# A change to a kernel

A Trainium2 kernel in raw Bass. Each change is traced through the code before it is run; then its result is given, and at the end why.

## The inputs

From the reference program:

~~~python
kernel_name = 'mk_audio_tower_d2_tok_audfeat1024_r4_da7015'
~~~

The reference program's inputs, by name, type and shape:

~~~text
x: float32 [64, 125, 256]
L0_tok_q: float32 [4, 256]
L0_tok_Wk: float32 [256, 256]
L0_tok_Wv: float32 [256, 256]
L0_attn_W_w: float32 [768, 256]
L0_attn_W_b: float32 [768]
L0_attn_proj_w: float32 [256, 256]
L0_attn_proj_b: float32 [256]
L0_attn_ln_g: float32 [256]
L0_attn_ln_b: float32 [256]
L0_attn_rpb: float32 [1023, 16]
L0_ffn_ln_gamma: float32 [256]
L0_ffn_ln_beta: float32 [256]
L0_ffn_router_w: float32 [256, 8]
L0_ffn_gate_up_w: float32 [8, 256, 2048]
L0_ffn_down_w: float32 [8, 1024, 256]
L0_ffn_shared_gate_up_w: float32 [256, 512]
L0_ffn_shared_down_w: float32 [256, 256]
L1_attn_norm_w: float32 [256]
L1_attn_v_w: float32 [256, 256]
L1_attn_v_b: float32 [256]
L1_attn_mx_w: float32 [896, 256]
L1_attn_mx_b: float32 [896]
L1_attn_h_w: float32 [256, 256]
L1_attn_h_b: float32 [256]
L1_attn_gamma: float32 [2, 128]
L1_attn_beta: float32 [2, 128]
L1_attn_alpha_rb: float32 [1, 128]
L1_attn_beta_rb: float32 [1, 128]
L1_attn_xproj_w: float32 [48, 256]
L1_attn_dt_w: float32 [256, 16]
L1_attn_dt_b: float32 [256]
L1_attn_A_log: float32 [256, 16]
L1_attn_D_p: float32 [256]
L1_ffn_ln1_g: float32 [256]
L1_ffn_ln1_b: float32 [256]
L1_ffn_ln2_g: float32 [256]
L1_ffn_ln2_b: float32 [256]
L1_ffn_w_qkv: float32 [256, 768]
L1_ffn_w_o: float32 [256, 256]
L1_ffn_w_gate: float32 [256, 8]
L1_ffn_w1: float32 [8, 256, 1024]
L1_ffn_b1: float32 [8, 1024]
L1_ffn_w2: float32 [8, 1024, 256]
L1_ffn_b2: float32 [8, 256]
~~~

## The kernel

This version passes the check below. Parts that the changes do not touch are left out, as marked.

~~~python
from contextlib import ExitStack
import numpy as np
import concourse.bass as bass
from concourse import mybir
F32 = mybir.dt.float32
U32 = mybir.dt.uint32
I32 = mybir.dt.int32
ALU = mybir.AluOpType
ACT = mybir.ActivationFunctionType
AX = mybir.AxisListType
P = 128
D = 256
KD = D // P
CLIPS, FRAMES, WIN = 64, 125, 8
S = 16
TOK = CLIPS * S
T = TOK // P
HALF = TOK // 2
HT = T // 2
POOL_HEADS = 4
H, HD = 16, 16
G = 4
E = 8
F = 1024
FB = F // P
FS = 256
Z = 128
NS = 16
DTR = 16
EPS = 1e-5
NEG = -1e30
TOP = 2
STEPS = TOP * TOK // P + E - 1
assert STEPS % 2 == 1
def layout(sizes):
    at, out = 0, {}
    for name, n in sizes:
        out[name] = (at, at + n)
        at += n
    return out, at
TOK_PACK, TOK_N = layout([("wk", KD * D), ("q", KD * POOL_HEADS), ("wv", KD * D), ("ident", P), ("tri", P), ("ones", P), ("steps", STEPS)])
L0_PACK, L0_N = layout([
    ("wq", KD * 512), ("wk", KD * 512), ("wv", KD * D), ("wo", KD * D), ("bq", G), ("bk", G),
    ("rel", H * 32), ("mask32", 32), ("ln_g", D), ("ln_b", D), ("gamma", KD), ("beta", KD),
    ("router", KD * E), ("sgu", KD * 2 * FS), ("sdn", FS // P * D), ("iota", E)])
GA_PACK, GA_N = layout([
# ... lines 47 to 49 left out
L1_PACK, L1_N = layout([
    ("wq", KD * 512), ("wk", KD * 512), ("wv", KD * D), ("wo", KD * D), ("g1", KD), ("b1", KD),
    ("g2", KD), ("b2", KD), ("router", KD * E), ("eb1", E * FB), ("eb2", D)])
ROW_PACK, ROW_N = layout([
    ("one", P), ("wv", D), ("wo", D), ("v", D), ("u", D), ("hx", D), ("h", D)])
def tower(nc, x, tok_w, l0_w, ga_w, l1_w, rows_w, moe0_gu, moe0_dn, moe1_up, moe1_dn, out, sorted_x, sorted_y):
    ctx = ExitStack()
    with ctx:
        def sb(name, cols, rows=P, dt=F32):
            return ctx.enter_context(nc.sbuf_tensor(name, [rows, cols], dt))
        def sem(name):
            return ctx.enter_context(nc.semaphore(name))
# ... lines 62 to 76 left out
        ssum = sb("ssum", 2 * H)
        tsc = sb("tsc", 2 * WIN * POOL_HEADS)
        tmx = sb("tmx", 2 * POOL_HEADS)
        tsum = sb("tsum", 2 * POOL_HEADS)
# ... lines 81 to 88 left out
        both = sb("both", T * E)
# ... lines 90 to 104 left out
        def rows3(a):
            return a[:, 0:T * D].rearrange("p (t d) -> p t d", t=T)
# ... lines 107 to 112 left out
        BUFS = (2, 3)
# ... lines 114 to 138 left out
        xwT = fm[:, 0:4096].rearrange("p (b w n) -> p b w n", b=2, w=2 * WIN)
        plT = fm[:, 4096:4608].rearrange("p (b k n) -> p b k n", b=2, k=KD)
        pooled = fm[:, 4608:5120].rearrange("p (b d) -> p b d", b=2)
        scan4 = fm[:, :].rearrange("p (a k n) -> p a k n", a=4, k=KD)
        dA, dBu, hs, hC = scan4[:, 0], scan4[:, 1], scan4[:, 2], scan4[:, 3]
# ... lines 144 to 151 left out
        xd = sb("xd", TOK, rows=48)
        def part(tensor, where, name, k=None, rows=P):
            a, b = where[name]
            ap = tensor[0:rows, a:b]
            return ap.rearrange("p (k n) -> p k n", k=k) if k else ap
        ident = part(tok_c, TOK_PACK, "ident")
        w0 = {n: part(l0_c, L0_PACK, n, k) for n, k in (
            ("wq", KD), ("wk", KD), ("wv", KD), ("wo", KD), ("bq", None), ("bk", None), ("mask32", None),
            ("ln_g", None), ("ln_b", None), ("gamma", None), ("beta", None), ("router", KD), ("sgu", KD),
            ("sdn", FS // P), ("iota", None))}
        rel = part(l0_c, L0_PACK, "rel").rearrange("p (h c) -> p h c", c=32)
        w1 = {n: part(l0_c, L1_PACK, n, k) for n, k in (
            ("wq", KD), ("wk", KD), ("wv", KD), ("wo", KD), ("g1", None), ("b1", None), ("g2", None),
            ("b2", None), ("router", KD), ("eb1", E))}
        eb2 = part(l0_c, L1_PACK, "eb2", rows=32)
# ... lines 167 to 174 left out
        ps = ctx.enter_context(nc.psum_tensor("ps", [P, 8, 512], F32))
# ... lines 176 to 180 left out
        qk_sum, qk_ready = sem("qk_sum"), sem("qk_ready")
        xw_turned, xw_copied, tok_scored, tok_shift = (sem(n) for n in ("xw_turned", "xw_copied", "tok_scored", "tok_shift"))
        tok_exp, tok_pooled, pool_turned, pool_copied = (sem(n) for n in ("tok_exp", "tok_pooled", "pool_turned", "pool_copied"))
        tok_out, h_ready, h_shifted = sem("tok_out"), sem("h_ready"), sem("h_shifted")
        var_ready, rstd_ready, normed, turned, cols_ready = (sem(n) for n in ("var_ready", "rstd_ready", "normed", "turned", "cols_ready"))
        qv_filled, qv_taken, k_filled, k_taken = (sem(n) for n in ("qv_filled", "qv_taken", "k_filled", "k_taken"))
# ... lines 187 to 215 left out
        XG_PARTS = ((0, 2), (2, 8), (8, STEPS + 1))
        NORM_SCALE = {1: (w0["gamma"], w0["beta"]), 2: (ga["norm"], None), 3: (w1["g1"], w1["b1"]), 4: (w1["g2"], w1["b2"])}
        @block.sync
        def _(sp):
            W = ((gu_w, moe0_gu), (up_w, moe1_up))
            def load_expert(n, e, b):
                sbuf, dram = W[n]
                dn = (moe0_dn, moe1_dn)[n]
                ix = bass.ds(e, 1)
                sp.dma_start(sbuf[:, b], dram[ix].rearrange("o p k f -> p (o k) f")).then_inc(expert_in[b], 16)
                sp.dma_start(dn_w[n][:, b], dn[ix].rearrange("o p f d -> p (o f) d")).then_inc(expert_in[b], 16)
            def loaded(n, b, count):
                sp.wait_ge(expert_in[b], count * 32 + (E // BUFS[0] * 32 if n and b < BUFS[0] else 0))
                sp.sem_inc(moe["expert_ready"], 1)
            def first_experts(n):
                if n == 1:
                    sp.wait_ge(moe["y_filled"], STEPS + 1)
                for b in range(BUFS[n]):
                    load_expert(n, b, b)
                for b in range(BUFS[n]):
                    loaded(n, b, 1)
# ... lines 237 to 241 left out
                def follow(e, b, count):
                    end = sp.value_load(ends[0:1, bass.ds(e, 1)], min_val=0, max_val=STEPS)
                    sp.wait_ge(moe["y_filled"], n * (STEPS + 1) + (end + 1))
                    load_expert(n, e + BUFS[n], b)
                    loaded(n, b, count)
# ... lines 247 to 259 left out
            for n in range(2):
                sp.dma_start(sorted_x[n].rearrange("(s p) d -> p s d", p=P),
                             zero[:, :].unsqueeze(1).to_broadcast([P, STEPS + 1, D])).then_inc(zeroed, 16)
            sp.wait_ge(tok_pooled, T)
            first_experts(0)
            serve_experts(0)
# ... lines 266 to 273 left out
            sp.wait_ge(out_done, 32)
        @block.tensor
        def _(pe):
            def mm(o, a, b, start, stop_, **kw):
                return nc.tensor.matmul(o, a, b, start=start, stop=stop_, **kw)
            def turn_cols(n):
                src = xh if n == 0 else ya
                for half in range(2):
                    pe.wait_ge(normed, n * T + HT * (half + 1))
                    for k in range(KD):
                        for i in range(HT):
                            last = nc.tensor.transpose(ps[:, 2 * half + k, P * i:P * i + P],
                                                       src[:, HT * half + i, P * k:P * k + P], ident)
                        last.then_inc(turned, 1)
            def project(n, w, bias):
                jd, ja = n * 16, n * 8
                for half in range(2):
# ... lines 291 to 305 left out
                    for t in range(HT * half, HT * half + HT):
                        pe.wait_ge(qv_taken, jd - 1)
                        o = ps[:, 4 + jd % 2, 0:D]
                        for k in range(KD):
                            last = mm(o, xc[:, k, P * t:P * t + P], w["wv"][:, k, :], k == 0, k == 1 and not bias)
                        if bias:
                            last = mm(o, row["one"], row["wv"], False, True)
                        last.then_inc(qv_filled, 1)
                        jd += 1
            def attend(n, w, bias):
                pe.wait_ge(qv_taken, 16 * (n + 1))
                pe.wait_ge(k_taken, 8 * (n + 1))
                b0 = n * T
                def scores(t):
                    if t >= 1:
                        pe.wait_ge(score_taken, b0 + t)
                    for m in range(G):
                        for g in range(G):
                            for j in range(G):
                                tok = slice(P * t + 32 * g, P * t + 32 * g + 32)
                                c = 32 * m
                                last = mm(ps[32 * g:32 * g + 32, j, c:c + 32], qc[32 * j:32 * j + 32, m, tok],
                                          kc[32 * j:32 * j + 32, m, tok], True, True)
                    last.then_inc(scored, 1)
                def mix(t):
                    pe.wait_ge(probs_ready, b0 + t + 1)
                    if t >= 2:
                        pe.wait_ge(mix_copied, b0 + t - 1)
                    for hh in range(H):
                        for g in range(G):
                            c = HD * hh
                            q = slice(32 * g, 32 * g + 32)
                            last = mm(ps[q, 4 + t % 2, c:c + HD], pT[q, t % 2, (hh % G) * G + hh // G, :],
                                      v[q, t, HD * hh:HD * hh + HD], True, True)
                    last.then_inc(mixed, 1)
                def turn_mix(t):
                    pe.wait_ge(mix_copied, b0 + t + 1)
                    if t >= 1:
                        pe.wait_ge(mixT_copied, b0 + t)
                    for k in range(KD):
                        last = nc.tensor.transpose(ps[:, 6, P * k:P * k + P], ya[:, t, P * k:P * k + P], ident)
                    last.then_inc(mix_turned, 1)
                def out_proj(t):
                    pe.wait_ge(mixT_copied, b0 + t + 1)
                    if t >= 1:
                        pe.wait_ge(resid_ready, b0 + t)
                    o = ps[:, 7, 0:D]
                    for k in range(KD):
                        last = mm(o, oT[:, t % 2, k, :], w["wo"][:, k, :], k == 0, k == 1 and not bias)
                    if bias:
                        last = mm(o, row["one"], row["wo"], False, True)
                    last.then_inc(projected, 1)
                for i in range(T + 4):
                    if i < T:
                        scores(i)
                    if 2 <= i <= T + 1:
                        mix(i - 2)
                    if 3 <= i <= T + 2:
                        turn_mix(i - 3)
                    if i >= 4:
                        out_proj(i - 4)
            def route(n, w):
                pe.wait_ge(cols_ready, (1, 4)[n] * 4 + 4)
                for t in range(T):
                    for k in range(KD):
                        last = mm(ps[:, 4, E * t:E * t + E], xc[:, k, P * t:P * t + P], w["router"][:, k, :], k == 0, k == 1)
                last.then_inc(routed, 1)
            def rank(n):
                pe.wait_ge(both_ready, n + 1)
                o = ps[:, 5, 0:T * E]
                for j in range(1, T):
                    mm(o[:, j * E:], ones, both[:, 0:(T - j) * E], j == 1, False, skip_group_check=True)
                mm(o, part(tok_c, TOK_PACK, "tri"), both[:, :], False, True, skip_group_check=True)
                for t in range(T):
                    last = mm(ps[:, 6, 0:E], ones, both[:, t * E:(t + 1) * E], t == 0, t == T - 1)
                last.then_inc(ranked, 1)
            def experts(n):
                w_in = (gu_w, up_w)[n]
                def turn_x(s, b):
                    pe.wait_ge(moe["xg_now_ready"], n * (STEPS + 1) + (s + 1))
                    for k in range(KD):
                        last = nc.tensor.transpose(ps[:, 6, P * k:P * k + P], xg_now[:, b, P * k:P * k + P], ident)
                    last.then_inc(moe["xg_turned"], 1)
                def hidden(s, b, first):
# ... lines 390 to 403 left out
                def turn_hidden(s, j, first):
                    pe.wait_ge(moe["hid_ready"], n * 2 * STEPS + (s * 2 + (j + 1)))
                    if not first:
                        pe.wait_ge(moe["hidT_ready"], n * 2 * STEPS + (s * 2 + (j - 1)))
                    for i in range(4):
                        last = nc.tensor.transpose(ps[:, 4 + j, P * i:P * i + P], hid[:, j, P * i:P * i + P], ident)
                    last.then_inc(moe["hid_turned"], 1)
                def down(s, b):
                    buf = pe.value_load(step_b[0:1, bass.ds(s, 1)], min_val=0, max_val=BUFS[n] - 1)
                    pe.wait_ge(moe["hidT_ready"], n * 2 * STEPS + (s * 2 + 2))
                    pe.wait_ge(moe["y_taken"], n * (STEPS + 1) + (s + 1))
                    w = dn_w[n][:, bass.ds(buf, 1)]
                    for f in range(FB):
                        last = mm(ps[:, 7, 0:D], hidT[:, b, f, :], w[:, :, f, :].rearrange("p o d -> p (o d)"), f == 0, f == FB - 1)
                    last.then_inc(moe["y_filled"], 1)
                pe.wait_ge(slots_ready, n + 1)
                pe.sem_inc(moe["y_filled"], 1)
                turn_x(0, 0)
                hidden(0, 0, True)
                turn_hidden(0, 0, True)
                turn_x(1, 1)
                turn_hidden(0, 1, True)
                with pe.Fori(0, STEPS // 2) as it:
                    for u in range(2):
                        s, b = it * 2 + (u + 1), (u + 1) % 2
                        hidden(s, b, False)
                        turn_hidden(s, 0, False)
                        turn_x(s + 1, 1 - b)
                        down(it * 2 + u, 1 - b)
                        turn_hidden(s, 1, False)
                down(STEPS - 1, (STEPS - 1) % 2)
            pe.wait_ge(w_tok, 16)
            ones = part(tok_c, TOK_PACK, "ones")
            wk = part(tok_c, TOK_PACK, "wk", KD)
            qh = part(tok_c, TOK_PACK, "q", KD)
            wv = part(tok_c, TOK_PACK, "wv", KD)
            for m in range(KD):
                for k in range(KD):
                    last = mm(ps[:, 7, POOL_HEADS * m:POOL_HEADS * m + POOL_HEADS], wk[:, k, P * m:P * m + P], qh[:, k, :], k == 0, k == 1)
            last.then_inc(qk_sum, 1)
            for i in range(T + 2):
                if i < T:
                    pe.wait_ge(x_in[i], 16)
                    for b in range(4):
                        if i >= 1:
                            pe.wait_ge(xw_copied, 4 * (i - 1) + b + 1)
                        for c in range(4):
                            w, k = 2 * b + c // 2, c % 2
                            last = nc.tensor.transpose(ps[:, b, P * c:P * c + P], frames[:, i, w, P * k:P * k + P], ident)
                        last.then_inc(xw_turned, 1)
                if i >= 2:
                    t = i - 2
                    pe.wait_ge(tok_pooled, t + 1)
                    if t >= 1:
                        pe.wait_ge(pool_copied, t)
                    for k in range(KD):
                        last = nc.tensor.transpose(ps[:, 5, P * k:P * k + P], pooled[:, t % 2, P * k:P * k + P], ident)
                    last.then_inc(pool_turned, 1)
                if i < T:
                    if i == 0:
                        pe.wait_ge(qk_ready, 1)
                    pe.wait_ge(xw_copied, 4 * (i + 1))
                    if i >= 1:
                        pe.wait_ge(tok_shift, i)
                    for w in range(WIN):
                        for k in range(KD):
                            last = mm(ps[:, 4, POOL_HEADS * w:POOL_HEADS * w + POOL_HEADS], xwT[:, i % 2, 2 * w + k, :],
                                      qk[:, POOL_HEADS * k:POOL_HEADS * k + POOL_HEADS], k == 0, k == 1)
                    last.then_inc(tok_scored, 1)
                if i >= 2:
                    t = i - 2
                    pe.wait_ge(pool_copied, t + 1)
                    if t >= 2:
                        pe.wait_ge(h_ready, t - 1)
                    for k in range(KD):
                        last = mm(ps[:, 6, D * (t % 2):D * (t % 2) + D], plT[:, t % 2, k, :], wv[:, k, :], k == 0, k == 1)
                    last.then_inc(tok_out, 1)
            pe.wait_ge(w_l0, 32)
            turn_cols(0)
            project(0, w0, True)
            attend(0, w0, True)
            turn_cols(1)
            route(0, w0)
            rank(0)
            for half in range(2):
                tok = slice(HALF * half, HALF * half + HALF)
                for fb in range(FS // P):
                    n = 2 * half + fb
                    if n >= 2:
                        pe.wait_ge(sh_hid, n - 1)
                    for part_, bank in ((0, n % 2), (1, 2 + n % 2)):
                        for k in range(KD):
                            c = FS * part_ + P * fb
                            if n < 2 and k == 0 and part_ == 0:
                                pe.wait_ge(cols_ready, 8)
                            last = mm(ps[:, bank, :], w0["sgu"][:, k, c:c + P], xc[:, k, tok], k == 0, k == 1)
                    last.then_inc(sh_filled, 1)
                for fb in range(FS // P):
                    pe.wait_ge(sh_hid, 2 * half + fb + 1)
                    if half == 0 and fb == 0:
                        pe.wait_ge(slots_ready, 1)
                    for i in range(HT):
                        o = ps[:, 4 + 2 * half + i // 2, D * (i % 2):D * (i % 2) + D]
                        last = mm(o, hid[:, fb, P * i:P * i + P], w0["sdn"][:, fb, :], fb == 0 and i % 2 == 0,
                                  fb == FS // P - 1, skip_group_check=True)
                last.then_inc(sh_down, 1)
            pe.wait_ge(sh_added, T)
            experts(0)
            turn_cols(2)
            pe.wait_ge(w_ga, 16)
            pe.wait_ge(cols_ready, 12)
# ... lines 515 to 531 left out
            def sum_states(n):
                for dk in range(KD):
                    pe.wait_ge(c_used, KD * n + dk + 1)
                    for half in range(2):
                        last = mm(ps[:, 2 * dk + half, :], ident, hC[:, dk, HALF * half:HALF * half + HALF],
                                  n == 0, n == NS - 1, skip_group_check=True)
                    last.then_inc(y_summed, 1)
            for n in range(NS):
                for r, bank, used, full in ((DTR + n, 4, b_used, b_spread), (DTR + NS + n, 6, c_used, c_spread)):
                    if n >= 1:
                        pe.wait_ge(used, KD * n)
                    for half in range(2):
                        last = mm(ps[:, bank + half, :], ident[0:48, r:r + 1].to_broadcast([48, P]),
                                  xd[:, HALF * half:HALF * half + HALF], True, True)
                    last.then_inc(full, 1)
# ... lines 547 to 574 left out
            for i in range(T + 3):
# ... lines 576 to 580 left out
                if 1 <= i <= T:
                    t = i - 1
                    pe.wait_ge(g_probs, t + 1)
                    if t >= 2:
                        pe.wait_ge(g_copied, t - 1)
                    nc.tensor.transpose(ps[:, 2 + t % 2, 0:P], gsc[:, t % 2, :], ident).then_inc(g_turned, 1)
                if 2 <= i <= T + 1:
                    t = i - 2
# ... lines 589 to 616 left out
            for t in range(T):
                bank = 4 + t // 4
                last = nc.tensor.transpose(ps[0:E, bank, P * (t % 4):P * (t % 4) + P], comb[:, E * t:E * t + E], ident)
            last.then_inc(comb_turned, 1)
            pe.wait_ge(comb_copied, 2)
# ... lines 622 to 626 left out
        def _(act):
            steps = [0]
            def link(ins):
                steps[0] += 1
                ins.then_inc(act_step, 1)
                act.wait_ge(act_step, steps[0])
            def take_cols(n):
                for half in range(2):
                    for k in range(KD):
                        act.wait_ge(turned, n * 4 + 2 * half + k + 1)
                        o = xc[:, k, HALF * half:HALF * half + HALF]
                        if n == 0:
                            a = nc.scalar.copy(o, ps[:, 2 * half + k, :])
                        else:
                            g, b = NORM_SCALE[n]
                            a = nc.scalar.activation(o, ps[:, 2 * half + k, :], ACT.Identity, scale=g[:, k:k + 1],
                                                     bias=0.0 if b is None else b[:, k:k + 1])
                        a.then_inc(cols_ready, 1)
            def attend(n, w, bias):
                b0 = n * T
                for j in range(2 * G):
                    half, m = j // G, j % G
                    act.wait_ge(k_filled, n * 8 + j + 1)
                    nc.scalar.activation(kc[:, m, HALF * half:HALF * half + HALF], ps[:, 6 + j % 2, :], ACT.Identity,
                                         bias=w["bk"][:, m:m + 1] if bias else 0.0).then_inc(k_taken, 1)
                for i in range(T + 3):
                    if i < T:
                        act.wait_ge(shifted, b0 + i + 1)
                        nc.scalar.activation(sc[:, i % 2], sc[:, i % 2], ACT.Exp).then_inc(exped, 1)
                    if 2 <= i <= T + 1:
                        t = i - 2
                        act.wait_ge(mixed, b0 + t + 1)
                        nc.scalar.copy(ya[:, t, :], ps[:, 4 + t % 2, 0:D]).then_inc(mix_copied, 1)
                    if i >= 3:
                        t = i - 3
                        act.wait_ge(mix_turned, b0 + t + 1)
                        if t >= 2:
                            act.wait_ge(projected, b0 + t - 1)
                        nc.scalar.copy(oT[:, t % 2].rearrange("p k n -> p (k n)"), ps[:, 6, 0:D]).then_inc(mixT_copied, 1)
            def route(n):
                act.wait_ge(top_diff, n + 1)
                nc.scalar.activation(wgt[:, 0:T], wgt[:, 2 * T:3 * T], ACT.Exp).then_inc(top_exp, 1)
            def experts(n):
                def take_x(s, b, first):
                    act.wait_ge(moe["xg_turned"], n * (STEPS + 1) + (s + 1))
                    if not first:
                        act.wait_ge(moe["gu_filled"], n * 2 * STEPS + (s * 2 - 2))
                    g, shift = NORM_SCALE[(1, 4)[n]]
                    for k in range(KD):
                        last = nc.scalar.activation(xgT[:, b, k, :], ps[:, 6, P * k:P * k + P], ACT.Identity,
                                                    scale=g[:, k:k + 1], bias=shift[:, k:k + 1])
                    last.then_inc(moe["xgT_ready"], 1)
                def bias_now(s, b):
                    e = act.value_load(step_e[0:1, bass.ds(s, 1)], min_val=0, max_val=E - 1)
                    nc.scalar.copy(eb_now[:, b * FB:b * FB + FB], w1["eb1"].rearrange("p e f -> p (e f)")[:, bass.ds(e * FB, FB)]).then_inc(moe["bias_now_ready"], 1)
                def act_on(s, j, first):
                    act.wait_ge(moe["clipped"], s * 2 + (j + 1))
                    if not first:
                        act.wait_ge(moe["hid_ready"], n * 2 * STEPS + (s * 2 + (j - 1)))
                    nc.scalar.activation(gact[:, j], gclip[:, j], ACT.Silu).then_inc(moe["silued"], 1)
# ... lines 687 to 697 left out
                                                    bias=eb_now[:, b * FB + 4 * j + i:b * FB + 4 * j + i + 1])
                    last.then_inc(moe["hidT_ready"], 1)
                def store(s):
                    act.wait_ge(moe["y_taken"], n * (STEPS + 1) + (s + 2))
                    act.dma_start(sorted_y[n].rearrange("(s p) d -> p s d", p=P)[:, bass.ds(s, 1), :],
                                  y_all[:, bass.ds(s, 1), :]).then_inc(moe["y_stored"], 16)
                take_x(0, 0, True)
                if n == 1:
                    bias_now(0, 0)
                for j in range(2):
                    if n == 0:
                        act_on(0, j, True)
                take_hidden(0, 0, 0, True)
                take_x(1, 1, True)
                take_hidden(0, 1, 0, True)
                with act.Fori(0, STEPS // 2) as it:
                    for u in range(2):
                        s, b = it * 2 + (u + 1), (u + 1) % 2
                        if n == 1:
                            bias_now(s, b)
                        for j in range(2):
                            if n == 0:
                                act_on(s, j, False)
                        take_hidden(s, 0, b, False)
                        take_x(s + 1, 1 - b, False)
                        take_hidden(s, 1, b, False)
                        store(it * 2 + u)
                store(STEPS - 1)
            for t in range(T + 2):
                if t < T:
                    for b in range(4):
                        act.wait_ge(xw_turned, 4 * t + b + 1)
                        if t >= 2 and b == 0:
                            act.wait_ge(tok_scored, t - 1)
                        nc.scalar.copy(xwT[:, t % 2, 4 * b:4 * b + 4].rearrange("p w n -> p (w n)"), ps[:, b, :]).then_inc(xw_copied, 1)
                if t >= 2:
                    i = t - 2
                    act.wait_ge(pool_turned, i + 1)
                    if i >= 2:
                        act.wait_ge(tok_out, i - 1)
                    nc.scalar.copy(plT[:, i % 2].rearrange("p k n -> p (k n)"), ps[:, 5, 0:D]).then_inc(pool_copied, 1)
                if t < T:
                    act.wait_ge(tok_shift, t + 1)
                    a = tsc[:, 32 * (t % 2):32 * (t % 2) + 32]
                    nc.scalar.activation(a, a, ACT.Exp, scale=1.0 / 16).then_inc(tok_exp, 1)
            take_cols(0)
            attend(0, w0, True)
            take_cols(1)
            route(0)
            for n in range(4):
                act.wait_ge(sh_clipped, n + 1)
                nc.scalar.activation(gact[:, n % 2], gclip[:, n % 2], ACT.Silu).then_inc(sh_act, 1)
            act.wait_ge(sh_hid, 4)
            experts(0)
            act.wait_ge(w_ga, 16)
            take_cols(2)
            for half in range(2):
                act.wait_ge(xd_filled, half + 1)
                nc.scalar.copy(xd[:, HALF * half:HALF * half + HALF], ps[0:48, 6 + half, :]).then_inc(xd_copied, 1)
            for j in range(4):
                act.wait_ge(dt_filled, j + 1)
                last = nc.scalar.activation(fm[:, HALF * j:HALF * j + HALF], ps[:, j, :], ACT.Abs, bias=ga["dtb"][:, j // 2:j // 2 + 1])
                last.then_inc(dt_abs, 1)
            act.wait_ge(dt_abs, 4)
            link(nc.scalar.activation(fm[:, 0:2 * TOK], fm[:, 0:2 * TOK], ACT.Exp, scale=-1.0))
            nc.scalar.activation(fm[:, 2 * TOK:4 * TOK], fm[:, 0:2 * TOK], ACT.Ln, bias=1.0).then_inc(dt_log, 1)
            nc.scalar.activation(avec[:, :], ga["A"], ACT.Exp).then_inc(a_exp, 1)
            for t in range(T):
                act.wait_ge(gv_filled, t + 1)
                nc.scalar.activation(v[:, t, :], ps[:, 4 + t % 2, 0:D], ACT.Silu).then_inc(gv_done, 1)
            act.wait_ge(a_ready, 1)
            act.wait_ge(dtu_ready, 1)
            for n in range(NS):
                for dk in range(KD):
                    if n >= 1:
                        act.wait_ge(scanned, KD * (n - 1) + dk + 1)
                    later = "p (b s) -> p b s"
                    nc.scalar.activation(dA[:, dk, :].rearrange(later, s=S)[:, :, 1:S], dt[:, dk, :].rearrange(later, s=S)[:, :, 1:S], ACT.Exp,
                                         scale=avec[:, NS * dk + n:NS * dk + n + 1]).then_inc(decay, 1)
            act.wait_ge(y_ready, 4)
            nc.scalar.activation(mxT.rearrange("p k n -> p (k n)"), ypre.rearrange("p k n -> p (k n)"), ACT.Silu).then_inc(mx_ready, 1)
# ... lines 779 to 787 left out
            for i in range(T + 3):
                if i < T:
                    act.wait_ge(g_shifted, i + 1)
                    nc.scalar.activation(gsc[:, i % 2], gsc[:, i % 2], ACT.Exp, bias=smx[:, i % 2:i % 2 + 1],
                                         accum_out=ssum[:, i % 2:i % 2 + 1]).then_inc(g_exped, 1)
                if 1 <= i <= T:
# ... lines 794 to 816 left out
            def rstd(*halves):
                ve3, rs3, half3 = (a[:, :].rearrange("p (c t) -> p c t", c=2) for a in (ve, rs, neghalf))
                for half in halves:
                    r = slice(HT * half, HT * half + HT)
                    norms[0] += 1
                    pool.wait_ge(var_ready, norms[0])
                    nc.gpsimd.tensor_tensor(rs3[:, :, r], ve3[:, :, r], half3[:, :, r], ALU.pow).then_inc(rstd_ready, 1)
            def dispatch(n):
                pool.wait_ge(zeroed, 32)
                pool.wait_ge(slots_ready, n + 1)
                for t in range(T):
                    for c in range(TOP):
                        pool.indirect_dma_start(sorted_x[n], bass.IndirectOffsetOnAxis(slot[:, c * T + t:c * T + t + 1], 0),
                                                ya[:, t, :], None).then_inc(moe["scattered"], 16)
                pool.wait_ge(moe["y_stored"], n * 16 * STEPS + (16 * STEPS))
                for t in range(T):
                    for c in range(TOP):
                        pool.indirect_dma_start(yg[:, c, t, :], None, sorted_y[n],
                                                bass.IndirectOffsetOnAxis(slot[:, c * T + t:c * T + t + 1], 0)).then_inc(gathered[t // 2], 16)
# ... lines 836 to 845 left out
        def _(dve):
            steps = [0]
            def link(ins):
                steps[0] += 1
                ins.then_inc(dve_step, 1)
                dve.wait_ge(dve_step, steps[0])
# ... lines 852 to 855 left out
            def row_stats(src, t):
                nc.vector.bn_stats(stat3[:, t, :], src[:, t, :]).then_inc(stats_done, 1)
            def rstd(half):
                r = slice(HT * half, HT * half + HT)
                norms[0] += 1
                dve.wait_ge(stats_done, HT * norms[0])
                for t in range(HT * half, HT * half + HT):
                    last = nc.vector.bn_aggr(mv3[:, t, :], stat3[:, t, :])
                link(last)
                nc.vector.tensor_scalar(ve3[:, 0, r], mv3[:, r, 1], EPS, None, ALU.add)
                nc.vector.tensor_scalar(ve3[:, 1, r], mv3[:, r, 1], 1.0 + EPS, EPS * EPS, ALU.mult, ALU.add).then_inc(var_ready, 1)
                dve.wait_ge(rstd_ready, norms[0])
            def norm_to(o, src, which, half, signal=None):
                for t in range(HT * half, HT * half + HT):
                    last = nc.vector.tensor_scalar(o[:, t, :], src[:, t, :], mv3[:, t, 0:1], rs[:, T * which + t:T * which + t + 1],
                                                   ALU.subtract, ALU.mult)
                    if signal:
                        last.then_inc(signal, 1)
            def attend(n, w, bias, finish):
                b0 = n * T
                jd = n * 16
                scale = 1.0 / 16 if bias else HD ** -0.5
                for half in range(2):
                    for m in range(G):
                        dve.wait_ge(qv_filled, jd + 1)
                        nc.vector.tensor_scalar(qc[:, m, HALF * half:HALF * half + HALF], ps[:, 4 + jd % 2, :],
                                                w["bq"][:, m:m + 1] if bias else 0.0, scale, ALU.add, ALU.mult).then_inc(qv_taken, 1)
                        jd += 1
                    for t in range(HT * half, HT * half + HT):
                        dve.wait_ge(qv_filled, jd + 1)
                        nc.vector.tensor_copy(v[:, t, :], ps[:, 4 + jd % 2, 0:D]).then_inc(qv_taken, 1)
                        jd += 1
                if bias:
                    link(nc.vector.tensor_tensor(rel, rel, mask32[:, :].unsqueeze(1).to_broadcast([P, H, 32]), ALU.add))
                for i in range(T + 5):
                    if i >= 5:
                        t = i - 5
                        dve.wait_ge(projected, b0 + t + 1)
                        nc.vector.tensor_tensor(ub[:, t, :], ps[:, 7, 0:D], xh[:, t, :], ALU.add).then_inc(resid_ready, 1)
                        dve.wait_ge(resid_ready, b0 + t + 1)
                        row_stats(ub, t)
                    if i < T:
                        t = i
                        dve.wait_ge(scored, b0 + t + 1)
                        if t >= 2:
                            dve.wait_ge(probs_ready, b0 + t - 1)
                        add = (rel.rearrange("p (j m) c -> p j m c", j=G) if bias
                               else mask32[:, :].unsqueeze(1).unsqueeze(1).to_broadcast([P, G, G, 32]))
                        nc.vector.tensor_tensor(sc[:, t % 2].rearrange("p (j m) c -> p j m c", j=G),
                                                ps[:, 0:G, 0:P].rearrange("p j (m c) -> p j m c", m=G), add, ALU.add).then_inc(score_taken, 1)
                        dve.wait_ge(score_taken, b0 + t + 1)
                        mx = smx[:, H * (t % 2):H * (t % 2) + H]
                        link(nc.vector.tensor_reduce(mx, sc[:, t % 2], AX.X, ALU.max))
                        nc.vector.tensor_tensor(sc[:, t % 2], sc[:, t % 2], mx.unsqueeze(2).to_broadcast([P, H, 32]),
                                                ALU.subtract).then_inc(shifted, 1)
                    if 1 <= i <= T:
                        t = i - 1
                        dve.wait_ge(exped, b0 + t + 1)
                        sm = ssum[:, H * (t % 2):H * (t % 2) + H]
                        link(nc.vector.tensor_reduce(sm, sc[:, t % 2], AX.X, ALU.add))
                        link(nc.vector.reciprocal(sm, sm))
                        link(nc.vector.tensor_tensor(sc[:, t % 2], sc[:, t % 2], sm.unsqueeze(2).to_broadcast([P, H, 32]), ALU.mult))
                        if t >= 2:
                            dve.wait_ge(mixed, b0 + t - 1)
                        nc.vector.transpose(pT[:, t % 2].rearrange("p h c -> p (h c)"), sc[:, t % 2].rearrange("p h c -> p (h c)")).then_inc(probs_ready, 1)
                    if i == T:
                        finish(0)
                finish(1)
# ... lines 924 to 987 left out
                def x_now(s, b):
                    nc.vector.tensor_scalar(xg_now[:, b, :], xg[:, bass.ds(s, 1), :].rearrange("p o d -> p (o d)"), 1.0, None,
                                            ALU.mult).then_inc(moe["xg_now_ready"], 1)
# ... lines 991 to 1003 left out
                def take_y(s):
                    dve.wait_ge(moe["y_filled"], n * (STEPS + 1) + (s + 2))
                    nc.vector.tensor_scalar(y_all[:, bass.ds(s, 1), :].rearrange("p o d -> p (o d)"), ps[:, 7, 0:D], 1.0, None,
                                            ALU.mult).then_inc(moe["y_taken"], 1)
# ... lines 1008 to 1015 left out
                with dve.Fori(0, STEPS // 2) as it:
                    for u in range(2):
                        s, b = it * 2 + (u + 1), (u + 1) % 2
                        dve.wait_ge(moe["xg_turned"], n * (STEPS + 1) + (s))
                        x_now(s + 1, 1 - b)
                        elementwise(s, 0, False)
                        elementwise(s, 1, False)
                        take_y(it * 2 + u)
                take_y(STEPS - 1)
                w3 = wgt[:, :].rearrange("p (c t) -> p c t", c=3)
                for t in range(T):
                    if t % 2 == 0:
                        dve.wait_ge(gathered[t // 2], 16 * 2 * TOP * (n + 1))
                    for c in range(TOP):
                        if c:
                            dve.wait_ge(moe["added"], n * TOP * T + (TOP * t + c))
                        nc.vector.scalar_tensor_tensor(h[:, t, :], yg[:, c, t, :], w3[:, 1 + c, t:t + 1], h[:, t, :],
                                                       ALU.mult, ALU.add).then_inc(moe["added"], 1)
                    if finish:
                        dve.wait_ge(moe["added"], n * TOP * T + TOP * (t + 1))
                        row_stats(h, t)
                        if t % HT == HT - 1:
                            finish(t // HT)
            ones = part(tok_c, TOK_PACK, "ones")
            dve.wait_ge(qk_sum, 1)
            nc.vector.tensor_copy(qk[:, :], ps[:, 7, 0:KD * POOL_HEADS]).then_inc(qk_ready, 1)
            for i in range(T + 2):
                if i < T:
                    t = i
                    a = tsc[:, 32 * (t % 2):32 * (t % 2) + 32].rearrange("p (w h) -> p w h", w=WIN)
                    s = ps[:, 4, 0:32].rearrange("p (w h) -> p w h", w=WIN)
                    mx = tmx[:, 4 * (t % 2):4 * (t % 2) + 4]
                    dve.wait_ge(tok_scored, t + 1)
                    link(nc.vector.tensor_reduce(mx, s.rearrange("p w h -> p h w"), AX.X, ALU.max))
                    nc.vector.tensor_tensor(a, s, mx.unsqueeze(1).to_broadcast([P, WIN, POOL_HEADS]), ALU.subtract).then_inc(tok_shift, 1)
                if i >= 2:
                    t = i - 2
                    dve.wait_ge(tok_out, t + 1)
                    nc.vector.tensor_copy(h[:, t, :], ps[:, 6, D * (t % 2):D * (t % 2) + D]).then_inc(h_ready, 1)
                if 1 <= i <= T:
                    t = i - 1
                    a = tsc[:, 32 * (t % 2):32 * (t % 2) + 32].rearrange("p (w h) -> p w h", w=WIN)
                    sm = tsum[:, 4 * (t % 2):4 * (t % 2) + 4]
                    wb = wbar[:, WIN * (t % 2):WIN * (t % 2) + WIN]
                    dve.wait_ge(tok_exp, t + 1)
                    link(nc.vector.tensor_reduce(sm, a.rearrange("p w h -> p h w"), AX.X, ALU.add))
                    link(nc.vector.reciprocal(sm, sm))
                    link(nc.vector.scalar_tensor_tensor(a, a, 1.0 / POOL_HEADS, sm.unsqueeze(1).to_broadcast([P, WIN, POOL_HEADS]),
                                                        ALU.mult, ALU.mult))
                    link(nc.vector.tensor_reduce(wb, a, AX.X, ALU.add))
                    dve.wait_ge(x_in[t], 16)
                    if t >= 2:
                        dve.wait_ge(pool_turned, t - 1)
                    o = pooled[:, t % 2, :]
                    link(nc.vector.tensor_scalar(o, frames[:, t, 0, :], wb[:, 0:1], None, ALU.mult))
                    for w in range(1, WIN):
                        last = nc.vector.scalar_tensor_tensor(o, frames[:, t, w, :], wb[:, w:w + 1], o, ALU.mult, ALU.add)
                        if w < WIN - 1:
                            link(last)
                    last.then_inc(tok_pooled, 1)
                if i >= 2:
                    dve.wait_ge(h_ready, i - 1)
                    row_stats(h, i - 2)
                    if i - 2 == HT:
                        rstd(0)
                        norm_to(xh, h, 0, 0, normed)
            rstd(1)
            norm_to(xh, h, 0, 1, normed)
            dve.wait_ge(w_l0, 32)
            nc.vector.tensor_copy(mask32[:, :], w0["mask32"])
            link(nc.vector.tensor_copy(iota[:, :], w0["iota"]))
            def finish_0(half):
                mine = range(HT * half, HT * half + HT)
                rstd(half)
                for t in mine:
                    last = nc.vector.scalar_tensor_tensor(ub[:, t, :], ub[:, t, :], mv3[:, t, 0:1], w0["ln_g"], ALU.subtract, ALU.mult)
                link(last)
                for t in mine:
                    if t == 0:
                        dve.wait_ge(h_shifted, T)
                    nc.vector.scalar_tensor_tensor(h[:, t, :], ub[:, t, :], rs[:, t:t + 1], h[:, t, :], ALU.mult, ALU.add).then_inc(h_ready, 1)
                for t in mine:
                    dve.wait_ge(h_ready, T + t + 1)
                    row_stats(h, t)
                rstd(half)
                norm_to(ya, h, 1, half, normed)
            attend(0, w0, True, finish_0)
            route(0)
            def gate_times_up(n, filled, clip_, acted, ready):
                def clip():
                    nc.vector.tensor_scalar(gclip[:, n % 2], ps[:, n % 2, :], -10.0, 10.0, ALU.max, ALU.min).then_inc(clip_, 1)
                def mult():
                    nc.vector.tensor_tensor(hid[:, n % 2], gact[:, n % 2], ps[:, 2 + n % 2, :], ALU.mult).then_inc(ready, 1)
                return clip, mult
            for n in range(4):
                clip, mult = gate_times_up(n, sh_filled, sh_clipped, sh_act, sh_hid)
                dve.wait_ge(sh_filled, n + 1)
# ... lines 1113 to 1121 left out
            def finish_experts(half):
                rstd(half)
                norm_to(ya, h, 1, half, normed)
                norm_to(xh, h, 0, half)
# ... lines 1126 to 1163 left out
                nc.vector.scalar_tensor_tensor(ypre[:, dk, tok], xc[:, dk, tok], ga["D"][:, dk:dk + 1], ps[:, j, :],
                                               ALU.mult, ALU.add).then_inc(y_ready, 1)
# ... lines 1166 to 1202 left out
            def finish_1(half):
                rstd(half)
                norm_to(ya, ub, 0, half, normed)
                for t in range(HT * half, HT * half + HT):
                    nc.vector.tensor_tensor(h[:, t, :], h[:, t, :], ub[:, t, :], ALU.add).then_inc(h_ready, 1)
            attend(1, w1, False, finish_1)
            dve.wait_ge(h_ready, 3 * T)
            route(1)
            dve.wait_ge(comb_turned, 1)
# ... lines 1212 to 1218 left out
def kernel(**inp):
# ... lines 1220 to 1223 left out
    def blocks(w):
        k, n = w.shape
        return w.reshape(k // P, P, n).transpose(1, 0, 2).reshape(P, -1)
    def per_feature(b):
        return b.reshape(-1, P).T
    def everywhere(b):
        return np.broadcast_to(b, (P, b.shape[-1]))
    def padded_heads(w):
        w = w.reshape(w.shape[0], H, HD)
        out = np.zeros((w.shape[0], H, 32), f32)
        out[:, :, :HD] = w
        return out.reshape(w.shape[0], H * 32)
    def on_rows(w, rows=P):
        out = np.zeros((rows, w.shape[1]), f32)
        out[:w.shape[0]] = w
        return out
    def pack(parts, where, n, rows=P):
        out = np.zeros((rows, n), f32)
        for name, (s, e) in where.items():
            out[:, s:e] = parts[name]
        return out
    x = np.zeros((CLIPS, P, D), f32)
    x[:, :FRAMES] = a["x"]
    x = x.reshape(T, P, WIN * D)
    tok_w = pack({"wk": blocks(a["L0_tok_Wk"]), "q": blocks(a["L0_tok_q"].T), "wv": blocks(a["L0_tok_Wv"].T),
                  "ident": np.eye(P, dtype=f32), "tri": np.triu(np.ones((P, P), f32), 1), "ones": np.ones((P, P), f32),
                  "steps": everywhere(np.arange(STEPS, dtype=f32))}, TOK_PACK, TOK_N)
    tok = np.arange(P)
# ... lines 1252 to 1265 left out
    l0_w = pack({
        "wq": blocks(padded_heads(w[0:D].T)), "wk": blocks(padded_heads(w[D:2 * D].T)), "wv": blocks(w[2 * D:].T),
        "wo": blocks(a["L0_attn_proj_w"].T), "bq": per_feature(padded_heads(bq[None])[0]),
        "bk": per_feature(padded_heads(bk[None])[0]), "rel": rel, "mask32": mask32,
# ... lines 1270 to 1276 left out
    ga_w = pack({
# ... lines 1278 to 1282 left out
        "bes": be[swap][:, None], "mask": mask128}, GA_PACK, GA_N)
    wq, wk, wv = np.split(a["L1_ffn_w_qkv"], 3, axis=1)
    l1_w = pack({
        "wq": blocks(padded_heads(wq)), "wk": blocks(padded_heads(wk)), "wv": blocks(wv), "wo": blocks(a["L1_ffn_w_o"]),
        "g1": per_feature(a["L1_ffn_ln1_g"]), "b1": per_feature(a["L1_ffn_ln1_b"]),
        "g2": per_feature(a["L1_ffn_ln2_g"]), "b2": per_feature(a["L1_ffn_ln2_b"]), "router": blocks(a["L1_ffn_w_gate"]),
# ... lines 1289 to 1292 left out
    rows_w = pack({
        "one": first, "wv": on_rows(bv[None], 32), "wo": on_rows(a["L0_attn_proj_b"][None], 32),
        "v": on_rows(a["L1_attn_v_b"][None], 32), "u": on_rows(mx_b[None, 0:D], 32),
        "hx": on_rows(mx_b[None, 640:896], 32), "h": on_rows(a["L1_attn_h_b"][None], 32)}, ROW_PACK, ROW_N, 32)
    def expert_blocks(w3):
        e, k, n = w3.shape
        return np.ascontiguousarray(w3.reshape(e, k // P, P, n).transpose(0, 2, 1, 3))
# ... lines 1300 to 1304 left out
    args = [nc.dram_tensor(n, v_.shape, F32, kind="ExternalInput").ap() for n, v_ in arrays.items()]
    out = nc.dram_tensor("out", (TOK, D), F32, kind="ExternalOutput").ap()
    scratch = [[nc.dram_tensor(f"{n}{i}", (rows, D), F32, kind="Internal").ap() for i in range(2)]
# ... lines 1308 to 1312 left out
~~~

## The check

Each version is built for the chip and then run in the instruction-level simulator with its race detector on. The run must end, and the outputs must be finite and agree with the reference within bounds. A version can fail by a data race, a semaphore race, a deadlock, NaN or inf, wrong values, a read of memory that it has not written, or a refusal by the build. The simulator fills memory that was never written with NaN and refuses most reads of bytes that still belong to an earlier tile.

## Change 1, to the kernel above

~~~diff
--- before.py
+++ after.py
@@ -451,14 +451,6 @@
                             w, k = 2 * b + c // 2, c % 2
                             last = nc.tensor.transpose(ps[:, b, P * c:P * c + P], frames[:, i, w, P * k:P * k + P], ident)
                         last.then_inc(xw_turned, 1)
-                if i >= 2:
-                    t = i - 2
-                    pe.wait_ge(tok_pooled, t + 1)
-                    if t >= 1:
-                        pe.wait_ge(pool_copied, t)
-                    for k in range(KD):
-                        last = nc.tensor.transpose(ps[:, 5, P * k:P * k + P], pooled[:, t % 2, P * k:P * k + P], ident)
-                    last.then_inc(pool_turned, 1)
                 if i < T:
                     if i == 0:
                         pe.wait_ge(qk_ready, 1)
@@ -472,11 +464,17 @@
                     last.then_inc(tok_scored, 1)
                 if i >= 2:
                     t = i - 2
+                    pe.wait_ge(tok_pooled, t + 1)
+                    if t >= 1:
+                        pe.wait_ge(pool_copied, t)
+                    for k in range(KD):
+                        last = nc.tensor.transpose(ps[:, 5, P * k:P * k + P], pooled[:, t % 2, P * k:P * k + P], ident)
+                    last.then_inc(pool_turned, 1)
                     pe.wait_ge(pool_copied, t + 1)
                     if t >= 2:
                         pe.wait_ge(h_ready, t - 1)
                     for k in range(KD):
-                        last = mm(ps[:, 6, D * (t % 2):D * (t % 2) + D], plT[:, t % 2, k, :], wv[:, k, :], k == 0, k == 1)
+                        last = mm(ps[:, 6 + t % 2, 0:D], plT[:, t % 2, k, :], wv[:, k, :], k == 0, k == 1)
                     last.then_inc(tok_out, 1)
             pe.wait_ge(w_l0, 32)
             turn_cols(0)
@@ -730,16 +728,16 @@
                         if t >= 2 and b == 0:
                             act.wait_ge(tok_scored, t - 1)
                         nc.scalar.copy(xwT[:, t % 2, 4 * b:4 * b + 4].rearrange("p w n -> p (w n)"), ps[:, b, :]).then_inc(xw_copied, 1)
+                if t < T:
+                    act.wait_ge(tok_shift, t + 1)
+                    a = tsc[:, 32 * (t % 2):32 * (t % 2) + 32]
+                    nc.scalar.activation(a, a, ACT.Exp, scale=1.0 / 16).then_inc(tok_exp, 1)
                 if t >= 2:
                     i = t - 2
                     act.wait_ge(pool_turned, i + 1)
                     if i >= 2:
                         act.wait_ge(tok_out, i - 1)
                     nc.scalar.copy(plT[:, i % 2].rearrange("p k n -> p (k n)"), ps[:, 5, 0:D]).then_inc(pool_copied, 1)
-                if t < T:
-                    act.wait_ge(tok_shift, t + 1)
-                    a = tsc[:, 32 * (t % 2):32 * (t % 2) + 32]
-                    nc.scalar.activation(a, a, ACT.Exp, scale=1.0 / 16).then_inc(tok_exp, 1)
             take_cols(0)
             attend(0, w0, True)
             take_cols(1)
@@ -1048,10 +1046,6 @@
                     dve.wait_ge(tok_scored, t + 1)
                     link(nc.vector.tensor_reduce(mx, s.rearrange("p w h -> p h w"), AX.X, ALU.max))
                     nc.vector.tensor_tensor(a, s, mx.unsqueeze(1).to_broadcast([P, WIN, POOL_HEADS]), ALU.subtract).then_inc(tok_shift, 1)
-                if i >= 2:
-                    t = i - 2
-                    dve.wait_ge(tok_out, t + 1)
-                    nc.vector.tensor_copy(h[:, t, :], ps[:, 6, D * (t % 2):D * (t % 2) + D]).then_inc(h_ready, 1)
                 if 1 <= i <= T:
                     t = i - 1
                     a = tsc[:, 32 * (t % 2):32 * (t % 2) + 32].rearrange("p (w h) -> p w h", w=WIN)
@@ -1074,6 +1068,9 @@
                             link(last)
                     last.then_inc(tok_pooled, 1)
                 if i >= 2:
+                    t = i - 2
+                    dve.wait_ge(tok_out, t + 1)
+                    nc.vector.tensor_copy(h[:, t, :], ps[:, 6 + t % 2, 0:D]).then_inc(h_ready, 1)
                     dve.wait_ge(h_ready, i - 1)
                     row_stats(h, i - 2)
                     if i - 2 == HT:
~~~

### Trace

1. The diff, in order.
 - PE: the transposes of `pooled` into bank 5 (`tok_pooled`, `pool_copied`, `pool_turned`) move behind the score matmuls.
 - PE: the output matmul leaves the two halves of bank 6 for `ps[:, 6 + t % 2, 0:D]`, banks 6 and 7.
 - ACT: Exp on `tsc` (`tok_shift`, `tok_exp`) moves ahead of the `plT` copy (`pool_turned`, `tok_out`, `pool_copied`).
 - DVE: the copy to `h` (`tok_out`, `h_ready`) moves behind pooling and reads the new banks.

2. Does the new order close a cycle? T=8, so each loop has 10 trips.
 - Trip 0: PE transposes and scores; `tok_scored`=1. DVE shifts; ACT exps. No trip-0 instruction needs pooling.
 - Trip 1: PE scores need `xw_copied`≥8 and `tok_shift`≥1. DVE pools tile 0 after `tok_exp`≥1.
 - Trip 2: scoring gives `tok_scored`=3. Pool transposes need `tok_pooled`≥1 from DVE trip 1. ACT exp 2 needs `tok_shift`≥3, which needs only those scores and the end of DVE trip 1; ACT then copies `plT` tile 0. The PE matmul needs `pool_copied`≥1. DVE pools tile 1, then waits `tok_out`≥1.

3. A middle trip, 5: PE waits `tok_shift`≥5 (DVE trip 4, behind the `tok_out`≥2 ending trip 3, which PE trip 3 supplied). Pool transposes of tile 3 need `tok_pooled`≥4 (DVE trip 4) and `pool_copied`≥3 (ACT trip 4). ACT exp 5 needs `tok_shift`≥6, after PE's scores and DVE's trip-4 wait `tok_out`≥3, met by PE trip 4. The matmul then needs `pool_copied`≥4 and `h_ready`≥2. Each wait points to an earlier trip or an earlier phase.

4. Last trips: DVE trip 8 pools tile 7 with `tok_exp`≥8 and `pool_turned`≥6, from PE trip 7. PE trip 9 needs `tok_pooled`≥8, `pool_copied`≥7, then 8, and `h_ready`≥6. DVE reaches `h_ready`=8 in trip 9. No cycle appears; counts end at their old totals.

5. Can PE write bank 6 or 7 while DVE copies from it? Tile t shares its bank with t-2. Its wait `h_ready`≥t-1 means the copy of t-2 has completed. The copy of t-1 may overlap, but it is in the other bank. At t=3 the wait is 2, covering tile 1 in bank 7. The split matters: `tok_pooled`≥t+1 no longer covers the copy of t-1.

6. First use of bank 7: the qk sums lie there and tile 1 has no `h_ready` guard. PE waited `qk_ready`≥1 in trip 0; that increment is attached to the DVE copy reading bank 7. Tile 0 uses bank 6. Each group begins with start at k=0 and closes before the next in its bank; 256 fp32 columns fit a bank.

7. After the loop, `project` fills K banks 6 and 7 (partly left out), but `turn_cols(0)` precedes it and waits `normed`≥8. The last four of those increments follow `rstd(1)`, whose `stats_done` wait follows statistics on all `h` rows, each behind `h_ready`. The copies from both banks are finished.

8. Banks 4 and 5: scores of i wait `tok_shift`≥i, after the linked reduce and the subtract; transposes of t wait `pool_copied`≥t. Both remain closed.

9. SBUF reuse. `plT` tile i waits `tok_out`≥i-1, hence the matmul of i-2 is complete. `pooled` tile t waits `pool_turned`≥t-1. `xwT` waits `tok_scored`≥t-1. `tsc` tile t is overwritten after DVE's linked reduce of t-2 in trip t-1, with ACT's exp already awaited.

10. `wbar`: tile t's reduce could overtake the unlinked last pooling instruction of t-2. By then DVE has waited `tok_out`≥t-1, which follows `pool_turned` and `tok_pooled`≥t-1. The old reader is complete.

11. `h[t]` is now written just before `dve.wait_ge(h_ready, i - 1)`, with t+1=i-1, so `row_stats` sees landed data. At i=6, `rstd(0)` has statistics for tiles 0 to 4 against its wait of 4. The Python variable `t` is reset before the copy. Expert loads wait `tok_pooled`≥8; this needs all scores, hence all PE reads of `frames`. `h_ready` keeps one incrementing engine.

12. Weighing: no fault remains in the printed lines. The riskiest access is tile 1's write into bank 7, closed by `pe.wait_ge(qk_ready, 1)`; later writes are closed by `pe.wait_ge(h_ready, t - 1)`. The Trainium skill's "PSUM — Partial Sum Buffer" requires separation by bank and quadrant, which these waits give. The forecast is a pass.

Verdict before the run: it passes the check (chance of passing: 95 in 100).

### Result

The version passed the check.

## Why change 1 passed

A near version failed with a data race:

~~~text
PsumBankConflict: PSUM bank conflict (core 0): PE WRITE(ps) and the earlier DVE READ(ps) both use PSUM bank 6, partitions 0-31, and nothing orders them: the earlier instruction is DVE instruction #122 and engine PE is only synchronized with DVE instructions through #121.
Prior Instruction I-5939 : DVE TensorCopy wait:S[tok_out]>=6 out=[dt.float32@h_rows_set+1280:[[2048, 128], [1, 256]]] in=[dt.float32@ps_set+3328:[[4096, 128], [1, 256]]]  update:S[h_ready]++1
[cut]
~~~

From that version to this one:

~~~diff
--- before.py
+++ after.py
@@ -475,5 +475,5 @@
                         pe.wait_ge(h_ready, t - 1)
                     for k in range(KD):
-                        last = mm(ps[:, 6, D * (t % 2):D * (t % 2) + D], plT[:, t % 2, k, :], wv[:, k, :], k == 0, k == 1)
+                        last = mm(ps[:, 6 + t % 2, 0:D], plT[:, t % 2, k, :], wv[:, k, :], k == 0, k == 1)
                     last.then_inc(tok_out, 1)
             pe.wait_ge(w_l0, 32)
@@ -1071,5 +1071,5 @@
                     t = i - 2
                     dve.wait_ge(tok_out, t + 1)
-                    nc.vector.tensor_copy(h[:, t, :], ps[:, 6, D * (t % 2):D * (t % 2) + D]).then_inc(h_ready, 1)
+                    nc.vector.tensor_copy(h[:, t, :], ps[:, 6 + t % 2, 0:D]).then_inc(h_ready, 1)
                     dve.wait_ge(h_ready, i - 1)
                     row_stats(h, i - 2)
~~~

The change moves DVE's copy to `h` behind pooling. In the starting kernel that copy of tile t-1 preceded `last.then_inc(tok_pooled, 1)` for tile t, so PE's `pe.wait_ge(tok_pooled, t + 1)` covered it.

After the move, tiles 1 to 5 are still covered indirectly. ACT's Exp in trip t+2 waits for a `tok_shift` issued after that copy's `h_ready` wait, and PE then waits `pool_copied`. Trips 8 and 9 have no Exp. For tile 6, PE has `tok_pooled`≥7 and `h_ready`≥5, and neither covers the copy of tile 5.

The near version's message fits. The DVE copy waits `tok_out`≥6, writes `h` at 1280 = 5·256 and reads `ps` at 3328 = 6·512+256, so it is tile 5. PE is synchronized through #121, likely the last pooling instruction of tile 6, and the copy is #122. The message does not print the PE write; it is likely the output matmul of tile 6, in the other half of bank 6.

`ps[:, 6 + t % 2, 0:D]` on both sides puts tile 5 in bank 7 and tile 6 in bank 6, whose last copy, tile 4, is covered by `pe.wait_ge(h_ready, t - 1)`. The deciding rule, ordering by PSUM bank and quadrant rather than by column, comes from the message and the Trainium skill's PSUM page.

On a chip. No chip run of this version is shown, and a pass in the simulator leaves that open.

The trace in hindsight. The forecast was right. Step 5 decided it: it names the lost `tok_pooled` cover and closes it with the bank split and `h_ready`≥t-1.

Step 5 is false in its general claim "The copy of t-1 may overlap". For tiles 1 to 5, ACT's Exp waits `tok_shift`≥t+3 before the `plT` copy, so PE's `pool_copied`≥t+1 already covers that copy. Overlap is open only for tiles 6 and 7. Step 12 ranks tile 1 as riskiest, while the near version breaks likely at tile 6.

Steps 7 and 11 lean partly on left-out lines: the K fills in `project`, and which buffers the expert loads share. The pass settles the cycle question of steps 2 to 4 for the simulator.

To carry over. When a PSUM evacuation moves behind the increment that PE waits on, recheck each tile's bank, including the last trips, where another engine's conditional instruction and its indirect ordering drop out. If PE may run one tile ahead, its waits must cover the last copy from the same bank, not merely from the same columns.
